# A change to a kernel

A Trainium2 kernel in raw Bass. Each change is traced through the code before it is run; then its result is given, and at the end why.

## The inputs

From the reference program:

~~~python
kernel_name = 'mk_flamingo_gated_d4_seqx_r8_4cd68b'
~~~

The reference program's inputs, by name, type and shape:

~~~text
x: float32 [16, 128, 128]
ctx_1024: float32 [16, 128, 128]
mask_1x1xSxS2_ik0: int32 [1, 1, 128, 128]
g_xattn: float32 [4]
g_ffn: float32 [4]
L0_ffn_Wr: float32 [128, 8]
L0_ffn_Wg: float32 [8, 128, 256]
L0_ffn_Wu: float32 [8, 128, 256]
L0_ffn_Wd: float32 [8, 256, 128]
L1_xattn_hW: float32 [128, 128]
L1_xattn_hb: float32 [128]
L1_xattn_cW: float32 [128, 128]
L1_xattn_cb: float32 [128]
L1_xattn_qW: float32 [128, 128]
L1_xattn_qb: float32 [128]
L1_xattn_kW: float32 [128, 128]
L1_xattn_kb: float32 [128]
L1_xattn_vW: float32 [128, 128]
L1_xattn_vb: float32 [128]
L1_xattn_oW: float32 [128, 128]
L1_xattn_ob: float32 [128]
L1_ffn_router_w: float32 [16, 128]
L1_ffn_bias: float32 [16]
L1_ffn_gate_w: float32 [16, 128, 128]
L1_ffn_up_w: float32 [16, 128, 128]
L1_ffn_down_w: float32 [16, 128, 128]
L1_ffn_sh_gate_w: float32 [128, 256]
L1_ffn_sh_up_w: float32 [128, 256]
L1_ffn_sh_down_w: float32 [256, 128]
L2_xattn_Wq: float32 [128, 128]
L2_xattn_bq: float32 [128]
L2_xattn_Wk: float32 [128, 128]
L2_xattn_bk: float32 [128]
L2_xattn_Wv: float32 [128, 128]
L2_xattn_bv: float32 [128]
L2_xattn_Wo: float32 [128, 128]
L2_xattn_bo: float32 [128]
L2_ffn_slot_init: float32 [64, 128]
L2_ffn_slot_scale: float32 [64, 1]
L2_ffn_w1: float32 [64, 256]
L2_ffn_b1: float32 [64]
L2_ffn_w2: float32 [64, 64]
L2_ffn_b2: float32 [64]
L2_ffn_gru_wih: float32 [384, 128]
L2_ffn_gru_whh: float32 [384, 128]
L2_ffn_gru_bih: float32 [384]
L2_ffn_gru_bhh: float32 [384]
L2_ffn_wv: float32 [128, 128]
L2_ffn_bv: float32 [128]
L2_ffn_wo: float32 [128, 128]
L2_ffn_bo: float32 [128]
L2_ffn_tau: float32 [1]
L3_xattn_w_q: float32 [128, 128]
L3_xattn_b_q: float32 [128]
L3_xattn_w_k: float32 [128, 128]
L3_xattn_b_k: float32 [128]
L3_xattn_w_v: float32 [128, 128]
L3_xattn_b_v: float32 [128]
L3_xattn_w_o: float32 [128, 128]
L3_xattn_b_o: float32 [128]
L3_ffn_gate_w: float32 [32, 128]
L3_ffn_gate_bias: float32 [32]
L3_ffn_w_gate: float32 [32, 64, 128]
L3_ffn_w_up: float32 [32, 64, 128]
L3_ffn_w_down: float32 [32, 128, 64]
L3_ffn_sh_gate: float32 [128, 128]
L3_ffn_sh_up: float32 [128, 128]
L3_ffn_sh_down: float32 [128, 128]
~~~

## The kernel

This version passes the check below. Parts that the changes do not touch are left out, as marked.

~~~python
from contextlib import ExitStack
import numpy as np
import concourse.bass as bass
from concourse import mybir
F32 = mybir.dt.float32
BF16 = mybir.dt.bfloat16
I32 = mybir.dt.int32
F32R = mybir.dt.float32r
ALU = mybir.AluOpType
ACT = mybir.ActivationFunctionType
AX = mybir.AxisListType
P = 128
NB = 16
GB = 4
NG = NB // GB
TG = GB * P
# ... lines 17 to 21 left out
HEADS, DK = 16, 8
HEAD_TILES = 4
COPIES = P // (HEAD_TILES * DK)
VW = 32
# ... lines 26 to 29 left out
MOE = {
# ... lines 31 to 39 left out
LAG = 8
GATES, UPS, ACTIVE, HIDDEN, BROADCAST = 2, 3, 3, LAG + 2, 6
MAIN = (1, 3, 4, 6, 7)
STEP = {p: NG * at for at, p in enumerate(MAIN)}
LAST = NG * len(MAIN)
PIECES = {1: ((0, 4), (4, 8), (8, 12), (12, 16)), 3: ((0, 5), (5, 10), (10, 14), (14, 18)),
# ... lines 46 to 62 left out
    at, n = {}, 0
    for name, (rows, cols) in table.items():
        at[name] = (rows, n, cols)
# ... lines 66 to 73 left out
        self.no, self.n0, self.r0, self.d0, self.k0 = {}, {}, {}, {}, {}
        n = r = d = k = 0
        for at, (p, m) in enumerate(MOE.items()):
# ... lines 77 to 87 left out
        self.eng, self.sem, self.n = eng, sem, 0
    def add(self, instruction):
        instruction.then_inc(self.sem, 1)
        self.n += 1
        return self.n
    def settle(self, n=None):
        self.eng.wait_ge(self.sem, self.n if n is None else n)
# ... lines 95 to 99 left out
def build(nc, small_d, const_d, constb_d, x_d, ctx_d, mask_d, moe_d, out_d, wrow_d):
    with ExitStack() as ctx:
        def sb(name, shape, dt=F32):
            return ctx.enter_context(nc.sbuf_tensor(name, shape, dt))
        def two_views(name, shape):
            with nc.sbuf_tensor(name, shape, F32) as full:
                pass
            return full, sb(name + "_r", shape, F32R)
        sems = {}
        def sem(name):
            if name not in sems:
                sems[name] = ctx.enter_context(nc.semaphore(name))
            return sems[name]
        T = ctx.enter_context(nc.psum_tensor("T", [P, TG], F32))
        Y = ctx.enter_context(nc.psum_tensor("Y", [P, TG], F32))
# ... lines 115 to 121 left out
        WCOLS = max(m["NC"] for m in MOE.values()) * P
        w_hi = [sb(f"{n}_hi", [P, WCOLS], F32R) for n in ("gate", "up")]
        w_raw, w_lo = zip(*[two_views(f"{n}_lo", [P, WCOLS]) for n in ("gate", "up", "down")])
        def S(name, a=0, b=None):
# ... lines 126 to 145 left out
        shared, shared_r = two_views("shared", [P, 29 * TG])
        class Area:
            def __init__(self):
                self.at = 0
            def at_tile(self, i, shape, of=shared):
                self.at = i * TG
                return self.tile(shape, of)
# ... lines 153 to 168 left out
        def norm_stats(st, g, negate=False):
# ... lines 170 to 202 left out
        def norm_act(act, s, h):
            act.wait_ge(sem("xt_ready"), s + 1)
            nc.scalar.copy(xhat_t[h][:], T[:]).then_inc(sem("xhat_t_ready"), 1)
        def result_act(act, p, s):
            act.wait_ge(sem("y_ready"), s + 1)
            if s > 0:
                act.wait_ge(sem("yt_ready"), s)
            nc.scalar.activation(ysb[:], Y[:], ACT.Identity, bias=ybias[:, p:p + 1],
                                 scale=tgate[:, p:p + 1]).then_inc(sem("ysb_ready"), 1)
        def piece(p, q):
            return slice(PIECES[p][q][0] * P, PIECES[p][q][1] * P)
        def weights_hi(act, p, q, k):
            act.wait_ge(sem(f"raw{p}_{q}"), 48 if p == 1 else 32)
            nc.scalar.copy(w_hi[k][:, piece(p, q)], w_raw[k][:, piece(p, q)]).then_inc(sem(f"w_hi{p}"), 1)
        def weights_lo(eng, e, p, q, k, done):
            c = piece(p, q)
            eng.wait_ge(sem(f"w_hi{p}"), 2 * q + k + 1)
            e.tensor_tensor(w_lo[k][:, c], w_raw[k][:, c], w_hi[k][:, c].bitcast(F32), ALU.subtract)\
                .then_inc(sem(done), 1)
        def weights_both(pool, p, q):
            c = piece(p, q)
            pool.wait_ge(sem(f"raw1_{q}"), 96)
            for k in range(2):
# ... lines 226 to 238 stand in the diff
        var0 = sb("var0", [P, NG, GB])
        rstd0 = sb("rstd0", [P, NG, GB])
        OUT0 = (Y, B[4], B[5], Y)
# ... lines 242 to 330 left out
        def p0_pool(pool, power):
            gp = nc.gpsimd
            def power0(g):
                pool.wait_ge(sem("p0_var"), g + 1)
                gp.tensor_tensor(rstd0[:, g, :], var0[:, g, :], minus_half[:], ALU.pow).then_inc(sem("p0_rstd"), 1)
# ... lines 336 to 389 left out
        def setup_dve(dve, st):
# ... lines 391 to 439 left out
            st.settle()
            st.add(v.tensor_scalar(rtau[:], rtau[:], 0.1, None, ALU.add))
            st.settle()
# ... lines 443 to 454 stand in the diff
        SETUP_PE = (4, 6, 12)
        area1 = Area()
        sg = [area1.tile([P, TG]) for i in range(ACTIVE)]
        bcs = [sb(f"bcs{i}", [P, TG])[:] for i in range(BROADCAST)]
        hid_at = area1.at
        hid = [area1.tile([P, TG]) for i in range(HIDDEN)]
        hid_low = [shared_r[:, hid_at + i * TG:hid_at + (i + 1) * TG] for i in range(HIDDEN)]
        x_hi0, x_hi0_r = two_views("x_hi0", [P, TG])
        x_lo0, x_lo0_r = two_views("x_lo0", [P, TG])
        x_hi = [x_hi0_r[:], area1.tile([P, TG], shared_r)]
        x_lo = [x_lo0_r[:], area1.tile([P, TG], shared_r)]
# ... lines 466 to 520 left out
        def route_top2(dve, st, p, g):
# ... lines 522 to 528 left out
            v.tensor_tensor(t["r1"][:], t["vals"][:, :, 0:E], t["m8"][:, :, 0:1].to_broadcast([P, GB, E]),
                            ALU.subtract).then_inc(sem("shifted"), 1)
# ... lines 531 to 582 left out
        def routing(dve, st, p, g):
            return (route_groups if MOE[p]["GK"] else route_top2)(dve, st, p, g)
        class Stream:
            def __init__(self, phases, ride):
                self.groups = [(p, g) for p in phases for g in range(NG)]
                self.first, self.chunks, self.at, self.ride = [], [], {}, {}
                for G, (p, g) in enumerate(self.groups):
                    self.first.append(len(self.chunks))
# ... lines 591 to 601 stand in the diff
                    to = self.groups[G + 1][0] if G < end else None
                    if G == end:
                        table = dict(xt=1, query=3, key=6, value=9, result=LAG + 3) if ride else dict(result=LAG + 2)
                    else:
                        table = dict(xt=1, logits=4, result=LAG + 3, turn=NC - 2 if MOE[to]["GK"] else NC - 3)
                    if (p, g) == (7, 0):
                        table.update(xt=1, logits=6)
                    if (p, g) == (1, 0):
                        table = dict(xt=8, logits=10, turn=NC)
                    for what, i in table.items():
                        self.at[what, self.first[G] + i] = G
                    if G < end:
                        self.at["stats", self.first[G] + NC - 7] = G
                if ride:
                    for g in range(NG):
                        u = self.first[g + 1] + LAG + 4
                        for engine, table in RIDE.items():
                            for d, steps in table.items():
                                for what in steps:
                                    self.ride.setdefault((engine, u + d), []).append((g, what))
            def upper(self, n):
                return B[GATES + n % self.ups]
            def hook(self, what, n):
                return self.at.get((what, n))
            def rides(self, engine, n):
                return self.ride.get((engine, n), ())
            def step(self, G):
                return STEP[self.groups[0][0]] + G
        RIDE = dict(
            pe={1: ("k",), 2: ("v",), 4: ("xt",), 5: ("q",), 6: ("score",), 10: ("turn",), 11: ("av",), 13: ("out",)},
            act={1: ("k",), 3: ("apply",), 4: ("xt",), 5: ("q",), 7: ("exp",), 10: ("turn",)},
            dve={0: ("stats",), 2: ("v",), 6: ("max",), 8: ("norm",), 11: ("add_q",), 13: ("update",)},
# ... lines 634 to 639 stand in the diff
                pe.wait_ge(sem("setup_done"), 1)
                if g:
                    pe.wait_ge(sem("ride_updated"), g)
# ... lines 643 to 677 left out
        def ride_act(act, g, what):
# ... lines 679 to 687 left out
            elif what == "xt":
                act.wait_ge(sem("ride_xt"), g + 1)
                nc.scalar.copy(xr_t, R[:]).then_inc(sem("ride_xhat_t"), 1)
# ... lines 691 to 699 left out
            else:
                act.wait_ge(sem("ride_turned"), g + 1)
                nc.scalar.copy(pt2, R[:]).then_inc(sem("ride_pt"), 1)
# ... lines 703 to 738 left out
        def ride_pool(pool, g, what):
            gp = nc.gpsimd
            if what == "power":
                pool.wait_ge(sem("ride_var"), g + 1)
                gp.tensor_tensor(rstd2[:], var2[:], minus_half[:], ALU.pow).then_inc(sem("ride_rstd"), 1)
                pool.wait_ge(sem("ride_rstd"), g + 1)
                gp.tensor_tensor(offset2[:], neg_mean2[:], rstd2[:], ALU.mult).then_inc(sem("ride_offset"), 1)
# ... lines 746 to 750 left out
        def product(out, w, cols, hi, lo, start=True, stop=True):
# ... lines 752 to 754 left out
        def after_down(eng, p, g, i):
            if i == MOE[p]["NC"] - 1:
                eng.wait_ge(sem("y_ready"), STEP[p] + g + 1)
            else:
                eng.wait_ge(sem("down_mm"), PLACE.d0[p] + g * (MOE[p]["NC"] - 1) + i + 1)
# ... lines 760 to 770 left out
        def x_high_act(act, p):
            act.wait_ge(sem("xhat_t_ready"), STEP[p] + 1)
            nc.scalar.copy(x_hi[0], xhat_t[0][:]).then_inc(sem("x_hi_ready"), 1)
# ... lines 774 to 782 left out
        def turned_act(act, p, g=0):
# ... lines 784 to 787 left out
            nc.scalar.copy(w_row[0:MOE[p]["E"], :], T[0:MOE[p]["E"], :]).then_inc(sem("w_row_ready"), 1)
        def x_low_dve(dve, p):
            dve.wait_ge(sem("x_hi_ready"), PLACE.no[p] + 1)
            nc.vector.tensor_tensor(x_lo[0], xhat_t[0][:], x_hi[0].bitcast(F32), ALU.subtract)\
# ... lines 792 to 794 left out
        def stream_down(pe, run, c):
            G, i = run.chunks[c]
            p, g = run.groups[G]
            m, n0 = MOE[p], run.n0
# ... lines 799 to 802 left out
            for q, (a, _) in enumerate(PIECES[p]):
                if (p, g, i) == (3, 0, a):
                    pe.wait_ge(sem(f"raw_down3_{q}"), 16)
# ... lines 806 to 817 stand in the diff
            if i < m["SHARED"]:
                pe.wait_ge(sem("product_ready"), n0 + c + 1)
            else:
                pe.wait_ge(sem("weighted"), PLACE.r0[p] + g * m["NR"] + i - m["SHARED"] + 1)
            at = i * P
            nc.tensor.matmul(Y[:], w_raw[2][:, at:at + P], hid[(n0 + c) % HIDDEN],
                             start=(i == 0), stop=(i == m["NC"] - 1))\
                .then_inc(sem("down_mm") if i < m["NC"] - 1 else sem("y_ready"), 1)
        def stream_pe(pe, run):
            n0, end = run.n0, len(run.chunks)
            def weights(p, i):
                for q, (a, _) in enumerate(PIECES[p]):
                    if i == a and p == 1 and q >= 2:
                        pe.wait_ge(sem("w_lo1_dve"), 2 * (q - 1))
                    elif i == a:
                        pe.wait_ge(sem(f"w_lo{p}"), 2 * (q + 1))
# ... lines 834 to 854 left out
            for n in range(end + LAG - (REST if run is STREAMS[0] else 0)):
                if n < end:
                    G, i = run.chunks[n]
                    p, g = run.groups[G]
                    if i == 0:
                        pe.wait_ge(sem("x_lo_ready"), PLACE.no[p] + g + 1)
                    if g == 0:
                        weights(p, i)
                    at = i * P
                    if n >= GATES:
                        pe.wait_ge(sem("sg_ready"), n0 + n - GATES + 1)
# ... lines 866 to 872 stand in the diff
                        pe.wait_ge(sem("p0_updated"), 2)
                    product(run.upper(n)[:], 1, slice(at, at + P), x_hi[g % 2], x_lo[g % 2])\
                        .then_inc(sem("upper_mm"), 1)
# ... lines 876 to 927 left out
                if G is not None:
                    p, g = run.groups[G + 1]
# ... lines 930 to 938 left out
        def stream_act(act, run):
            n0 = run.n0
            def apply(s, js):
                act.wait_ge(sem("offset_ready"), s)
                for j in js:
                    ins = nc.scalar.activation(xhat[s % 2][:, j * P:(j + 1) * P], token_tile(s % NG, j), ACT.Identity,
                                               bias=offset[:, j:j + 1], scale=rstd[:, j:j + 1])
                if GB - 1 in js:
# ... lines 947 to 958 stand in the diff
                    result_act(act, run.groups[G - 1][0], run.step(G) - 1)
                act.wait_ge(sem("gated_mm"), n0 + n + 1)
                if n >= ACTIVE:
                    act.wait_ge(sem("product_ready"), n0 + n - ACTIVE + 1)
                nc.scalar.activation(sg[(n0 + n) % ACTIVE], B[n % GATES][:], ACT.Silu).then_inc(sem("sg_ready"), 1)
                if i == LAG - 1 and n - 1 in run.split:
# ... lines 965 to 974 stand in the diff
                elif (p, n) == (7, 4):
                    heads_turned_act(act, 6, NG - 1)
                elif (p, n) == (7, 6):
                    result_act(act, 6, run.step(0) - 1)
                if run is STREAMS[0] and n in (3, 4):
                    apply(run.step(1), (0, 1) if n == 3 else (2, 3))
                for late in (3, 4) if run is STREAMS[0] else ():
                    H = run.hook("stats", n - late)
                    if H is not None and run.step(H) + 2 < LAST:
                        apply(run.step(H) + 2, (0, 1) if late == 3 else (2, 3))
                H = run.hook("xt", n - 1)
                if H is not None and run.step(H) + 1 < LAST:
                    s = run.step(H) + 1
                    norm_act(act, s, s % 2)
                    if H + 1 < len(run.groups):
                        nc.scalar.copy(x_hi[s % 2], T[:]).then_inc(sem("x_hi_ready"), 1)
# ... lines 991 to 993 left out
                for late in (1, 4):
                    H = run.hook("logits", n - late)
                    if H is not None and late == (1 if MOE[run.groups[H + 1][0]]["GK"] else 4):
                        scores_act(act, *run.groups[H + 1])
                H = run.hook("turn", n - 1)
                if H is not None:
                    turned_act(act, *run.groups[H + 1])
                for g, what in run.rides("act", n):
                    ride_act(act, g, what)
                if run is STREAMS[0] and n in SPLIT_ACT:
                    weights_hi(act, 3, *SPLIT_ACT[n])
            if len(run.chunks) - 1 in run.split:
                high(len(run.chunks) - 1)
            if run is STREAMS[1]:
                act.wait_ge(sem("y_ready"), LAST)
                act.wait_ge(sem("yt_ready"), LAST - 1)
                for h in range(2):
                    cols = slice(2 * h * P, 2 * (h + 1) * P)
# ... lines 1012 to 1019 stand in the diff
            for k in range(PLACE.k0[p], PLACE.k0[p] + NG * m["NR"] // m["PER"]):
                LOADED[k] = LOADED.get(k - BROADCAST, 0) + 16 * max(1, P // m["F"])
        def tile_loaded(p, k):
            k += PLACE.k0[p]
            return sem(f"bcs_loaded{k % BROADCAST}"), LOADED[k]
        def moe_sp(sp, p, g, between=None):
            m, k0 = MOE[p], PLACE.no[p]
# ... lines 1027 to 1030 left out
            for r in range(NR // PER):
# ... lines 1032 to 1038 left out
                    for half in range(2):
                        sp.dma_start(to[half * HALF:(half + 1) * HALF, :],
                                     wrow_d[k0 + g, 2 * r + half, :].partition_broadcast(HALF)).then_inc(loaded, 16)
                else:
# ... lines 1043 to 1048 stand in the diff
                    elif step == "upper":
                        sp.wait_ge(sem("upper_mm"), PLACE.n0[1] + 3 * MOE[1]["NC"] + min(PIECES[3][q][1], MOE[1]["NC"]))
                        for w in range(2):
                            sp.dma_start(w_raw[w][:, piece(3, q)], moe_d[3][w][:, piece(3, q)])\
                                .then_inc(sem(f"raw3_{q}"), 16)
                    else:
                        after_down(sp, 1, 3, min(PIECES[3][q][1], MOE[1]["NC"]) - 1)
                        sp.dma_start(w_raw[2][:, piece(3, q)], moe_d[3][2][:, piece(3, q)])\
                            .then_inc(sem(f"raw_down3_{q}"), 16)
        BETWEEN = {(1, 3): {4: (("upper", 0),), 6: (("upper", 1),)},
                   (3, 0): {0: (("upper", 2),), 1: (("down", 0), ("upper", 3)), 3: (("down", 1),),
# ... lines 1060 to 1062 left out
        for p, m in MOE.items():
            for k in range(NG * m["NR"] // m["PER"]):
                FREED[PLACE.k0[p] + k] = PLACE.r0[p] + m["PER"] * (k + 1)
        def stream_pool(pool, run):
            n0 = run.n0
            gp = nc.gpsimd
            def power(s):
                pool.wait_ge(sem("var_ready"), s + 1)
                gp.tensor_tensor(rstd[:], var[:], minus_half[:], ALU.pow).then_inc(sem("rstd_ready"), 1)
                if run is STREAMS[0]:
                    pool.wait_ge(sem("rstd_ready"), s + 2)
                    gp.tensor_tensor(offset[:], neg_mean[:], rstd[:], ALU.mult).then_inc(sem("offset_ready"), 1)
            def apply(s, js):
# ... lines 1076 to 1078 left out
                for j in js:
                    ins = gp.tensor_scalar(xhat[s % 2][:, j * P:(j + 1) * P], token_tile(s % NG, j),
                                           mv[:, j, 0:1], rstd[:, j:j + 1], ALU.subtract, ALU.mult)
# ... lines 1082 to 1085 left out
            for n, (G, i) in enumerate(run.chunks):
                p, g = run.groups[G]
                m = MOE[p]
                if i >= m["SHARED"]:
# ... lines 1090 to 1092 left out
                    if n in run.split:
                        pool.wait_ge(sem("sg_ready"), n0 + n + 1)
                        by_weight = sg[(n0 + n) % ACTIVE]
                    else:
                        pool.wait_ge(sem("product_ready"), n0 + n + 1)
                        by_weight = hid[(n0 + n) % HIDDEN]
# ... lines 1099 to 1110 stand in the diff
                    power(run.step(H) + 2)
                for j in range(GB):
                    H = run.hook("stats", n - 2 - j)
                    if H is not None and run.step(H) + 2 < LAST:
                        apply(run.step(H) + 2, (j,))
                for g, what in run.rides("pool", n):
                    ride_pool(pool, g, what)
                if run is STREAMS[0] and G + 1 == len(run.groups) and 11 <= i < 11 + HEAD_TILES:
                    one_head_pool(pool, 4, 0, 0, (i - 11,))
                if run is STREAMS[0] and n in SPLIT_POOL:
                    weights_lo(pool, gp, 3, *SPLIT_POOL[n], "w_lo3")
        def stream_dve(dve, st, run):
            n0 = run.n0
            st.restart()
            if run is STREAMS[0]:
                norm_stats(st, 1, True)
                pieces = iter(())
            else:
# ... lines 1129 to 1139 stand in the diff
                if i == 0:
                    st.restart()
                if n - 1 in run.split:
                    low(n - 1)
                up = run.upper(n)
                if n in run.split:
                    dve.wait_ge(sem("weighted"), PLACE.r0[p] + g * MOE[p]["NR"] + i - MOE[p]["SHARED"] + 1)
                    dve.wait_ge(sem("upper_mm"), n0 + n + 1)
                    nc.vector.tensor_tensor(up[:], sg[(n0 + n) % ACTIVE], up[:], ALU.mult)\
                        .then_inc(sem("product_ready"), 1)
                else:
                    dve.wait_ge(sem("sg_ready"), n0 + n + 1)
                    dve.wait_ge(sem("upper_mm"), n0 + n + 1)
                    if n >= HIDDEN:
                        before = run.chunks[n - HIDDEN]
                        after_down(dve, *run.groups[before[0]], before[1])
                    nc.vector.tensor_tensor(hid[(n0 + n) % HIDDEN], sg[(n0 + n) % ACTIVE], up[:], ALU.mult)\
# ... lines 1157 to 1170 left out
                H = run.hook("xt", n - 1)
                if H is not None and H + 1 < len(run.groups):
                    h = run.step(H + 1) % 2
                    dve.wait_ge(sem("x_hi_ready"), PLACE.no[run.groups[0][0]] + H + 2)
                    nc.vector.tensor_tensor(x_lo[h], T[:], x_hi[h].bitcast(F32), ALU.subtract)\
                        .then_inc(sem("x_lo_ready"), 1)
                H = run.hook("logits", n - 1)
# ... lines 1178 to 1180 left out
                H = run.hook("result", n)
# ... lines 1182 to 1186 left out
                H = run.hook("stats", n)
                if H is not None and run.step(H) + 2 < LAST:
                    norm_stats(st, (run.step(H) + 2) % NG, run is STREAMS[0])
            if len(run.chunks) - 1 in run.split:
                low(len(run.chunks) - 1)
        def tiles(j):
            return slice(j * P, (j + 1) * P)
        area4 = Area()
        SC, PT, PV = B[0:2], B[2], B[4:6]
        qh = [area4.at_tile(25 + i, [P, TG], shared_r) for i in range(HEAD_TILES)]
        kh = [area4.at_tile(23 + i, [P, TG], shared_r) for i in range(2)]
        k_each = [area4.at_tile(i, [P, HEAD_TILES, TG], shared_r) for i in (15, 9)]
        comp_hi = {"k": area4.at_tile(19, [P, TG], shared_r), "q": area4.at_tile(21, [P, TG], shared_r)}
        comp_lo = {"k": area4.at_tile(20, [P, TG], shared_r), "q": area4.at_tile(22, [P, TG], shared_r)}
        es = [area4.at_tile(13 + i, [P, TG]) for i in range(2)]
        pt = [area4.at_tile(i, [P, TG]) for i in range(2)]
        os = area4.at_tile(2, [P, TG])
        osb = area4.at_tile(5, [P, GB, HEADS, DK])
# ... lines 1205 to 1211 stand in the diff
        def fine_at(h):
            return vh[h][:].rearrange("p (m b) (y z) -> p m (b y) z", b=2, z=2 * DK)[:, :, 0:4:3, :]
        def coarse_at(h, k):
            return vc[h][k * HALF:(k + 1) * HALF].rearrange("p (m b) (y z) -> p m (b y) z", b=2, z=2 * DK)\
                [:, :, 2 * k:2 * k + 6:5, :]
        SCALEH = float(DK) ** -0.5
        QUADS = HEADS // HEAD_TILES
# ... lines 1219 to 1249 left out
        def compact_dve(dve, p, g, kq):
            _, e, _, _ = runs(p)
            dve.wait_ge(sem(f"compact_hi_{kq}"), e + g + 1)
            nc.vector.scalar_tensor_tensor(comp_lo[kq][:], T[:], S(f"b{kq}{p}"), comp_hi[kq].bitcast(F32),
                                           ALU.add, ALU.subtract).then_inc(sem(f"compact_lo_{kq}"), 1)
        def values_bank(p, g):
            return T if p == 4 and g < 2 else Y
# ... lines 1257 to 1269 left out
            ins.then_inc(sem("heads_v_mm"), 1)
        def values_dve(dve, p, g):
            _, e, _, eu = runs(p)
# ... lines 1273 to 1279 stand in the diff
            of = values_bank(p, g)
            if p == 4:
                ins = v.tensor_copy(fine, of[:].rearrange("p (m b d) -> p m b d", b=2, d=DK))
            else:
                half = fine.rearrange("p (j n) b d -> p j n b d", j=GB)
                half_of = of[:, 0:2 * P].rearrange("p (j n b d) -> p j n b d", j=GB, b=2, d=DK)
                for b in range(2):
                    v.tensor_copy(half[:, :, 0:HEADS // 4, b, :], half_of[:, :, :, b, :])
                for k in range(2):
                    ins = v.tensor_copy(
                        coarse_at(g % 2, k)[:, :, :, 0:DK],
                        of[0:HALF, 2 * P:4 * P].rearrange("p (m k b d) -> p m k b d", k=2, b=2, d=DK)[:, :, k, :, :])
# ... lines 1292 to 1302 left out
        def os_act(act, p, q):
# ... lines 1304 to 1308 left out
            nc.scalar.copy(os[:, 0:w], PV[q % 2][:, 0:w]).then_inc(sem("heads_os_ready"), 1)
        def divided_dve(dve, st, p, q):
# ... lines 1311 to 1319 left out
            v.tensor_tensor(dst, back[:, :, 0:DK].rearrange("p (x i) d -> p x i d", i=H8),
                            rden[:, 0:n].rearrange("p (x i) -> p x i", i=H8).unsqueeze(3)
                            .to_broadcast([P, n // H8, H8, DK]), ALU.mult).then_inc(sem("heads_osb_ready"), 1)
# ... lines 1323 to 1341 left out
        def heads_turned_act(act, p, g):
            _, e, _, _ = runs(p)
            act.wait_ge(sem("heads_oT_mm"), e + g + 1)
            nc.scalar.copy(oT[:], T[:]).then_inc(sem("heads_oT_ready"), 1)
        def output_pe(pe, p, g):
            _, e, _, _ = runs(p)
            pe.wait_ge(sem("heads_oT_ready"), e + g + 1)
            nc.tensor.matmul(Y[:], S(f"Wo{p}"), oT[:], start=True, stop=True).then_inc(sem("y_ready"), 1)
# ... lines 1350 to 1353 left out
        S4 = STEP[4]
# ... lines 1355 to 1377 left out
        def heads_pe(pe):
            mm = nc.tensor.matmul
            pe.wait_ge(sem("constb_loaded"), 16)
            def score(u):
# ... lines 1382 to 1390 left out
                else:
                    pe.wait_ge(sem("sg_ready"), len(STREAMS[0].chunks) - 1 + u)
# ... lines 1393 to 1404 left out
            def turn(u):
# ... lines 1406 to 1409 left out
                else:
                    pe.wait_ge(sem("product_ready"), len(STREAMS[0].chunks))
# ... lines 1412 to 1435 left out
            def rows(c):
                if c == 0:
                    pe.wait_ge(sem("x_updated"), S4 - 1)
                elif c + 1 < CYCLES:
                    pe.wait_ge(sem("compact_lo_k"), c + 2)
                else:
                    pe.wait_ge(sem("x_updated"), S4 + c - 1)
                pe.wait_ge(sem("xhat_ready"), S4 + c + 2)
# ... lines 1444 to 1446 left out
            def result(c):
                pe.wait_ge(sem("ysb_ready"), S4 + c)
# ... lines 1449 to 1455 left out
            for n in range(ALL + 3):
# ... lines 1457 to 1461 left out
                if c < CYCLES:
                    at = steps_of(c)
                    p, g = group(c)
                    if t == 4 and 3 <= c < 3 + NG:
                        pe.wait_ge(sem("x_updated"), S4 + c - 1)
# ... lines 1467 to 1473 left out
                    if t == 7 and c > 0:
# ... lines 1475 to 1478 left out
                        elif c == 2:
                            pe.wait_ge(sem("x_updated"), S4 + 1)
# ... lines 1481 to 1483 left out
                    if t == at["key"] and c + 1 < CYCLES:
                        if c:
                            pe.wait_ge(sem("heads_oT_ready"), c)
                        else:
                            pe.wait_ge(sem("xhat_t_ready"), S4 + 2)
# ... lines 1489 to 1499 left out
                    if t == at["value"] and c + 1 < CYCLES:
                        if c == 0:
                            pe.wait_ge(sem("x_updated"), S4)
# ... lines 1503 to 1525 left out
        def heads_act(act):
# ... lines 1527 to 1550 left out
            for n in range(ALL + 3):
# ... lines 1552 to 1565 left out
                if 0 <= u < ALL:
                    w = unit_width(u)
                    act.wait_ge(sem("heads_pt_mm"), u + 1)
                    if u == 0:
                        act.wait_ge(sem("product_ready"), len(STREAMS[0].chunks))
# ... lines 1571 to 1589 left out
        def key_sp(sp, p, g, a):
# ... lines 1591 to 1594 left out
            if q >= 2:
                sp.wait_ge(sem("heads_k_each"), q - 1)
            for k in range(COPIES):
                part = comp_hi["k"] if k % 2 == 0 else comp_lo["k"]
# ... lines 1599 to 1604 stand in the diff
            key_sp(sp, 4, 0, 3)
            query_sp(sp, 4, 0, 3)
            for c in range(1, CYCLES):
# ... lines 1608 to 1616 left out
                if c == 1:
                    sp.wait_ge(sem("y_ready"), S4)
                if c <= NG:
                    q = c - 1
                    for k in range(3):
                        sp.dma_start(w_raw[k][:, piece(7, q)], moe_d[7][k][:, piece(7, q)])\
                            .then_inc(sem(f"raw1_{q}"), 16)
        def one_head_pool(pool, p, g, a, heads=range(HEAD_TILES)):
            _, e, eq, eu = runs(p)
            q = eq + QUADS * g + a
            cols = slice(0, TG, P // width(p, a))
# ... lines 1628 to 1636 left out
        def heads_pool(pool):
# ... lines 1638 to 1642 left out
                nc.gpsimd.tensor_tensor(rstd5[:], var5[:], minus_half[:], ALU.pow).then_inc(sem("rstd5_ready"), 1)
            after_down(pool, 3, NG - 1, HID_EARLY)
            one_head_pool(pool, 4, 0, 1, (0,))
# ... lines 1646 to 1651 stand in the diff
                one_head_pool(pool, *group(c), 3)
                if c >= NG:
                    weights_both(pool, 7, c - NG)
                if c + 1 < CYCLES:
                    one_head_pool(pool, *group(c + 1), 0)
                if c + 2 == CYCLES:
                    power(S4 + CYCLES)
# ... lines 1659 to 1663 left out
        def heads_dve(dve, st):
            v = nc.vector
            def apply(s):
                dve.wait_ge(sem("rstd_ready"), s + 2)
                for j in range(GB):
                    ins = v.tensor_scalar(xhat[s % 2][:, tiles(j)], token_tile(s % NG, j),
                                          mv[:, j, 0:1], rstd[:, j:j + 1], ALU.subtract, ALU.mult)
# ... lines 1671 to 1792 left out
        def slots_act(act, c, t):
            f, old = riding(c), leaving(c)
            if t == 1 and old is not None:
                act.wait_ge(*slots_done("mm", "sv", old))
                nc.scalar.copy(sv5, Z[0:SLOTS, :]).then_inc(sem("slots_act"), 1)
            if t == 2 and f is not None:
                act.wait_ge(*slots_done("mm", "xt", f))
                nc.scalar.copy(xhat_t5, Z[:]).then_inc(sem("slots_act"), 1)
# ... lines 1801 to 1818 left out
            elif t == 14:
                act.wait_ge(*slots_done("mm", "at", f))
                nc.scalar.copy(at5, Y[0:SLOTS, :]).then_inc(sem("slots_act"), 1)
# ... lines 1822 to 1907 left out
        def _(sp):
# ... lines 1909 to 1915 left out
            for q in range(NG):
                for k in range(3):
                    sp.dma_start(w_raw[k][:, piece(1, q)], moe_d[1][k][:, piece(1, q)]).then_inc(sem(f"raw1_{q}"), 16)
# ... lines 1919 to 1929 left out
            for g in range(NG - 1):
                sp.wait_ge(sem("x_updated"), LAST - NG + 1 + g)
                c = slice(g * TG, (g + 1) * TG)
                sp.dma_start(out_d[:, c], X[:, c]).then_inc(sem("stored"), 16)
            for h in range(2):
                sp.wait_ge(sem("last_x"), h + 1)
                c = slice(((NG - 1) * GB + 2 * h) * P, ((NG - 1) * GB + 2 * h + 2) * P)
# ... lines 1937 to 1939 left out
        def _(pool):
            gp = nc.gpsimd
            gp.memset(minus_half[:], -0.5).then_inc(sem("rstd_ready"), 1)
            for p, m in MOE.items():
                t = route[p]
                for part in (t["vals"], t["rep"]) + ((t["gv"], t["grep"]) if m["GK"] else ()):
# ... lines 1946 to 1958 stand in the diff
                gp.tensor_tensor(rstd[:], var[:], minus_half[:], ALU.pow).then_inc(sem("rstd_ready"), 1)
            p0_pool(pool, power)
            for p in range(1, PHASES):
                if p in (1, 7):
                    stream_pool(pool, STREAMS[p // 7])
# ... lines 1964 to 1966 left out
        def _(act):
# ... lines 1968 to 1972 left out
            for p in range(1, PHASES):
                if p in (1, 7):
                    stream_act(act, STREAMS[p // 7])
# ... lines 1976 to 1993 left out
        def _(dve):
            st = Steps(dve, sem("dve_steps"))
            nc.vector.memset(ybias[:], 0.0).then_inc(sem("bias0_ready"), 1)
            dve.wait_ge(sem("lowest_ready"), 10)
# ... lines 1998 to 2015 left out
        at = max((t + 0.5) * 0.5 - 0.5, 0.0)
# ... lines 2017 to 2024 left out
def layout(**inputs):
# ... lines 2026 to 2057 left out
    def chunks(w):
# ... lines 2059 to 2094 left out
~~~

## The check

Each version is built for the chip and then run in the instruction-level simulator with its race detector on. The run must end, and the outputs must be finite and agree with the reference within bounds. A version can fail by a data race, a semaphore race, a deadlock, NaN or inf, wrong values, a read of memory that it has not written, or a refusal by the build. The simulator fills memory that was never written with NaN and refuses most reads of bytes that still belong to an earlier tile. The race detector takes semaphore waits and drains, with what follows from them, as order. Queue order serves between TensorE's matmuls and transposes, except in the row-tile case below; on another engine it does not order a compute instruction's write after an earlier compute instruction's read, whatever the distance. It also counts as data races, when nothing orders them, two engines on one PSUM bank and 32-partition quadrant, reads included; two matmuls from different row tiles of one tiling mode into one bank and quadrant; and two Pool instructions in which different Q7 cores both read or both write the same 16 partitions, the cores being counted from each operand's start partition. A wait on an engine's compute instruction covers its earlier compute instructions. Most reads of SBUF or PSUM bytes last written under another tensor's name are refused, padding included.

## Change 1, to the kernel above

~~~diff
--- before.py
+++ after.py
@@ -226,13 +226,20 @@
                 nc.gpsimd.tensor_copy(w_hi[k][:, c], w_raw[k][:, c]).then_inc(sem(f"w_hi{p}"), 1)
             for k in range(2):
                 weights_lo(pool, nc.gpsimd, p, q, k, f"w_lo{p}")
-        WHOLE, HIGHS = 5, 10
+        WHOLE, HIGHS, USED_UP = {3: 5, 7: 5}, 10, 8
+        SPARE = (24, 25, 26, 27, 28, 15, 16, 17, 18)
         late = Area()
-        down_hi = late.at_tile(15, [P, (MOE[7]["NC"] - WHOLE) * P], shared_r)
-        hid_hi = [late.at_tile(18 + i, [P, TG], shared_r) for i in range(HIGHS)]
-        def down_piece(q):
-            a, b = PIECES[7][q]
-            return slice((a - WHOLE) * P, (b - WHOLE) * P)
+        vc_all, vc_all_r = two_views("vc", [P, 2 * GB * HEADS // 4 * 2 * VW])
+        down_hi = {3: vc_all_r, 7: late.at_tile(15, [P, (MOE[7]["NC"] - WHOLE[7]) * P], shared_r)}
+        DOWN_NO = {3: 0, 7: len(PIECES[3]) - 1}
+        def hid_hi(run, n):
+            home, i = run.high[n]
+            if home == "late":
+                return late.at_tile(i, [P, TG], shared_r)
+            return (w_hi + list(w_lo[0:2]))[i % 4][:, i // 4 * TG:(i // 4 + 1) * TG]
+        def down_piece(p, q):
+            a, b = PIECES[p][q]
+            return slice((a - WHOLE[p]) * P, (b - WHOLE[p]) * P)
         area0 = Area()
         xhat0, sm = ([area0.tile([P, TG]) for g in range(NG)] for _ in range(2))
         mv0 = sb("mv0", [P, NG, GB, 2])
@@ -443,12 +450,9 @@
             st.add(v.reciprocal(rtau[:], rtau[:]))
             yield
             st.add(v.memset(vh[0][:], 0.0))
+            st.settle()
             yield
-            st.add(v.memset(vc[0][:], 0.0))
-            st.settle()
             st.add(v.memset(fine_at(0)[:, :, :, DK], 1.0))
-            for k in range(2):
-                st.add(v.memset(coarse_at(0, k)[:, :, :, DK], 1.0))
             st.settle()
             v.engine_nop().then_inc(sem("setup_done"), 1)
         SETUP_DVE = (2, 4, 6, 12, 14, 16, 17, 18, 19, 20)
@@ -591,11 +595,24 @@
                     self.chunks += [(G, i) for i in range(MOE[p]["NC"])]
                 self.n0 = PLACE.n0[phases[0]]
                 self.ups = UPS if ride else UPS + 1
-                self.split = {}
+                self.split, self.done = {}, 0
                 for n, (G, i) in enumerate(self.chunks):
                     p, g = self.groups[G]
-                    if p == 7 and g > 0 and i >= WHOLE:
+                    if p in WHOLE and g > 0 and i >= WHOLE[p]:
                         self.split[n] = len(self.split) + 1
+                self.high, self.freed, last = {}, {}, {}
+                for n, k in self.split.items():
+                    p, g = self.groups[self.chunks[n][0]]
+                    i = self.chunks[n][1]
+                    if p == 7:
+                        at = ("late", 18 + k % HIGHS)
+                    elif g < NG - 1:
+                        at = ("late", SPARE[k % len(SPARE)])
+                    elif i < USED_UP:
+                        at = ("late", 26 + i - WHOLE[3])
+                    else:
+                        at = ("weights", i - USED_UP)
+                    self.high[n], self.freed[n], last[at] = at, last.get(at), n
                 end = len(self.groups) - 1
                 for G, (p, g) in enumerate(self.groups):
                     NC = MOE[p]["NC"]
@@ -634,6 +651,7 @@
             pool={1: ("power",), 4: ("bias",)},
         )
         STREAMS = (Stream((1, 3), True), Stream((7,), False))
+        STREAMS[1].done = len(STREAMS[0].split)
         def ride_pe(pe, g, what):
             mm = nc.tensor.matmul
             if what == "k":
@@ -806,12 +824,12 @@
             if c in run.split:
                 for q, (a, _) in enumerate(PIECES[p]):
                     if (g, i) == (1, a):
-                        pe.wait_ge(sem("down_lo_ready"), q)
-                at, w = i * P, (i - WHOLE) * P
-                hi, lo = hid_hi[run.split[c] % HIGHS], hid_low[(n0 + c) % HIDDEN]
-                pe.wait_ge(sem("hid_lo_ready"), run.split[c])
-                nc.tensor.matmul(Y[:], down_hi[:, w:w + P], lo, start=False, stop=False)
-                nc.tensor.matmul(Y[:], down_hi[:, w:w + P], hi, start=False, stop=False)
+                        pe.wait_ge(sem("down_lo_ready"), DOWN_NO[p] + q)
+                at, w = i * P, (i - WHOLE[p]) * P
+                hi, lo, w_high = hid_hi(run, c), hid_low[(n0 + c) % HIDDEN], down_hi[p][:, w:w + P]
+                pe.wait_ge(sem("hid_lo_ready"), run.done + run.split[c])
+                nc.tensor.matmul(Y[:], w_high, lo, start=False, stop=False)
+                nc.tensor.matmul(Y[:], w_high, hi, start=False, stop=False)
                 nc.tensor.matmul(Y[:], w_lo[2][:, at:at + P], hi, start=False, stop=(i == m["NC"] - 1))\
                     .then_inc(sem("down_mm") if i < m["NC"] - 1 else sem("y_ready"), 1)
                 return
@@ -866,7 +884,7 @@
                     product(B[n % GATES][:], 0, slice(at, at + P), x_hi[g % 2], x_lo[g % 2])\
                         .then_inc(sem("gated_mm"), 1)
                     if n - run.ups in run.split:
-                        pe.wait_ge(sem("hid_lo_ready"), run.split[n - run.ups])
+                        pe.wait_ge(sem("hid_lo_ready"), run.done + run.split[n - run.ups])
                     elif n >= run.ups:
                         pe.wait_ge(sem("product_ready"), n0 + n - run.ups + 1)
                     elif p == 1 and n == 2:
@@ -947,12 +965,10 @@
                     ins.then_inc(sem("xhat_ready"), 1)
             def high(n):
                 act.wait_ge(sem("product_ready"), n0 + n + 1)
-                k = run.split[n]
-                if k > HIGHS:
-                    freed = next(c for c in run.split if run.split[c] == k - HIGHS)
-                    H, i = run.chunks[freed]
+                if run.freed[n] is not None:
+                    H, i = run.chunks[run.freed[n]]
                     after_down(act, *run.groups[H], i)
-                nc.scalar.copy(hid_hi[k % HIGHS], run.upper(n)[:]).then_inc(sem("hid_hi_ready"), 1)
+                nc.scalar.copy(hid_hi(run, n), run.upper(n)[:]).then_inc(sem("hid_hi_ready"), 1)
             for n, (G, i) in enumerate(run.chunks):
                 p, g = run.groups[G]
                 if i == LAG and G > 0 and n - 2 not in run.split:
@@ -965,10 +981,13 @@
                     result_act(act, run.groups[G - 1][0], run.step(G) - 1)
                 if n - 1 in run.split:
                     high(n - 1)
-                if p == 7 and n in DOWN_ACT:
-                    q = DOWN_ACT[n]
-                    act.wait_ge(sem(f"raw1_{q}"), 96)
-                    nc.scalar.copy(down_hi[:, down_piece(q)], w_raw[2][:, piece(7, q)])\
+                if (p, n) in DOWN_ACT:
+                    q = DOWN_ACT[p, n]
+                    if p == 7:
+                        act.wait_ge(sem(f"raw1_{q}"), 96)
+                    else:
+                        act.wait_ge(sem(f"raw_down3_{q}"), 16)
+                    nc.scalar.copy(down_hi[p][:, down_piece(p, q)], w_raw[2][:, piece(p, q)])\
                         .then_inc(sem("down_hi_ready"), 1)
                 if (p, n) == (1, 1):
                     turned_act(act, 1)
@@ -1012,8 +1031,8 @@
                     nc.scalar.activation(ysb[:, cols], Y[:, cols], ACT.Identity, bias=ybias[:, 7:8],
                                          scale=tgate[:, 7:8]).then_inc(sem("last_ysb"), 1)
         SPLIT_ACT = {57: (0, 0), 58: (0, 1), 62: (1, 0), 63: (1, 1), 66: (2, 0), 67: (2, 1), 69: (3, 0), 70: (3, 1)}
-        DOWN_ACT = {9: 1, 11: 2, 13: 3}
-        DOWN_POOL = {18: 1, 22: 2, 26: 3}
+        DOWN_ACT = {(7, 9): 1, (7, 11): 2, (7, 13): 3, (3, 74): 1, (3, 76): 2, (3, 78): 3}
+        DOWN_POOL = {(7, 18): 1, (7, 22): 2, (7, 26): 3, (3, 83): 1, (3, 87): 2, (3, 91): 3}
         SPLIT_POOL = {n + 1: qk for n, qk in SPLIT_ACT.items()}
         LOADED = {}
         for p, m in MOE.items():
@@ -1043,6 +1062,7 @@
                     sp.dma_start(to, wrow_d[k0 + g, r, :].partition_broadcast(P)).then_inc(loaded, 16)
                 for step, q in (between or {}).get(r, ()):
                     if step == "heads":
+                        after_down(sp, 3, NG - 2, MOE[3]["NC"] - 1)
                         key_sp(sp, 4, 0, 0)
                         query_sp(sp, 4, 0, 0)
                         key_sp(sp, 4, 0, 1)
@@ -1099,12 +1119,12 @@
                     gp.tensor_tensor(by_weight, by_weight,
                                      bcs[(PLACE.k0[p] + r // m["PER"]) % BROADCAST], ALU.mult)\
                         .then_inc(sem("weighted"), 1)
-                if p == 7 and n in DOWN_POOL:
-                    q = DOWN_POOL[n]
-                    c = piece(7, q)
-                    pool.wait_ge(sem("down_hi_ready"), q)
-                    after_down(pool, 7, 0, PIECES[7][q][1] - 1)
-                    gp.tensor_tensor(w_lo[2][:, c], w_raw[2][:, c], down_hi[:, down_piece(q)].bitcast(F32),
+                if (p, n) in DOWN_POOL:
+                    q = DOWN_POOL[p, n]
+                    c = piece(p, q)
+                    pool.wait_ge(sem("down_hi_ready"), DOWN_NO[p] + q)
+                    after_down(pool, p, 0, PIECES[p][q][1] - 1)
+                    gp.tensor_tensor(w_lo[2][:, c], w_raw[2][:, c], down_hi[p][:, down_piece(p, q)].bitcast(F32),
                                      ALU.subtract).then_inc(sem("down_lo_ready"), 1)
                 H = run.hook("stats", n - 1)
                 if H is not None and run.step(H) + 2 < LAST:
@@ -1129,11 +1149,11 @@
                 pieces = iter(())
             setup = setup_dve(dve, st)
             def low(n):
-                dve.wait_ge(sem("hid_hi_ready"), run.split[n])
+                dve.wait_ge(sem("hid_hi_ready"), run.done + run.split[n])
                 H, i = run.chunks[n - HIDDEN]
                 after_down(dve, *run.groups[H], i)
                 nc.vector.tensor_tensor(hid_low[(n0 + n) % HIDDEN], run.upper(n)[:],
-                                        hid_hi[run.split[n] % HIGHS].bitcast(F32), ALU.subtract)\
+                                        hid_hi(run, n).bitcast(F32), ALU.subtract)\
                     .then_inc(sem("hid_lo_ready"), 1)
             for n, (G, i) in enumerate(run.chunks):
                 p, g = run.groups[G]
@@ -1205,7 +1225,7 @@
         oT = area4.at_tile(6, [P, TG])
         oc = area4.at_tile(7, [P, 2, HEADS // 2, DK])
         vh = [sb(f"vh{h}", [P, GB * HEADS, VW]) for h in range(2)]
-        vc = [sb(f"vc{h}", [P, GB * HEADS // 4, 2 * VW]) for h in range(2)]
+        vc = [vc_all[:].rearrange("p (h n d) -> p h n d", h=2, d=2 * VW)[:, h] for h in range(2)]
         mxh = [sb(f"mxh{i}", [P, HEAD_TILES], F32R) for i in range(2)]
         minus_r = sb("minus_r", [P, P], F32R)
         rden = sb("rden", [P, GB * HEADS // 2])
@@ -1273,7 +1293,9 @@
             v = nc.vector
             dve.wait_ge(sem("heads_v_mm"), e + g + 1)
             if e + g == 1:
-                dve.wait_ge(sem("lowest_ready"), 15)
+                dve.wait_ge(sem("lowest_ready"), 12)
+            if e + g == NG:
+                dve.wait_ge(sem("coarse_ready"), 6)
             if e + g >= 2:
                 dve.wait_ge(sem("heads_pv_mm"), NU * (e + g - 1))
             fine = fine_at(g % 2)[:, :, :, 0:DK]
@@ -1599,6 +1621,7 @@
                 sp.dma_start(kh[a % 2][32 * k:32 * (k + 1), :].bitcast(F32), part[32 * a:32 * (a + 1), :].bitcast(F32))\
                     .then_inc(sem(f"heads_k{a % 2}"), 16)
         def heads_sp(sp):
+            after_down(sp, 3, NG - 1, USED_UP - 1)
             query_sp(sp, 4, 0, 1)
             key_sp(sp, 4, 0, 2)
             query_sp(sp, 4, 0, 2)
@@ -1646,6 +1669,14 @@
             power(S4 + 1)
             one_head_pool(pool, 4, 0, 1, (1, 2, 3))
             for c in range(CYCLES):
+                if c == 1:
+                    pool.wait_ge(sem("y_ready"), S4)
+                    for h in range(2):
+                        nc.gpsimd.memset(vc[h][:], 0.0).then_inc(sem("coarse_ready"), 1)
+                    for h in range(2):
+                        pool.wait_ge(sem("coarse_ready"), h + 1)
+                        for k in range(2):
+                            nc.gpsimd.memset(coarse_at(h, k)[:, :, :, DK], 1.0).then_inc(sem("coarse_ready"), 1)
                 one_head_pool(pool, *group(c), 2)
                 if c and c + 1 < CYCLES:
                     power(S4 + c + 1)
@@ -1946,13 +1977,9 @@
                     gp.memset(part[:], LOWEST).then_inc(sem("lowest_ready"), 1)
             gp.memset(ones5[:], 1.0).then_inc(sem("ones_ready5"), 1)
             gp.memset(vh[1][:], 0.0).then_inc(sem("lowest_ready"), 1)
-            gp.memset(vc[1][:], 0.0).then_inc(sem("lowest_ready"), 1)
+            pool.wait_ge(sem("lowest_ready"), 11)
+            gp.memset(fine_at(1)[:, :, :, DK], 1.0).then_inc(sem("lowest_ready"), 1)
             pool.wait_ge(sem("lowest_ready"), 12)
-            gp.memset(fine_at(1)[:, :, :, DK], 1.0).then_inc(sem("lowest_ready"), 1)
-            for k in range(2):
-                pool.wait_ge(sem("lowest_ready"), 13 + k)
-                gp.memset(coarse_at(1, k)[:, :, :, DK], 1.0).then_inc(sem("lowest_ready"), 1)
-            pool.wait_ge(sem("lowest_ready"), 15)
             pool.wait_ge(sem("rstd_ready"), 1)
             def power(s):
                 pool.wait_ge(sem("var_ready"), s + 1)
~~~

### Trace

1. The hunks in order.
- Line 226: `WHOLE` per phase, `USED_UP = 8`, `SPARE` tiles 24-28 and 15-18; `vc_all`/`vc_all_r`; `down_hi[3] = vc_all_r`; `DOWN_NO`; `hid_hi(run, n)` homes in `shared_r`, `w_hi`, `w_lo[0:2]`.
- Line 443: the `vc[0]` memsets leave `setup_dve`; `settle` moves before the `yield`.
- Line 591: phase 3 chunks with g > 0, i >= 5 join `split`; `high`, `freed`.
- Lines 634, 806, 866, 1129: `done` offsets on `hid_lo_ready`, `hid_hi_ready`; `DOWN_NO` on `down_lo_ready`.
- Line 947: `high` waits through `freed`.
- Lines 965, 1012, 1099: phase 3 `down_hi` copies at n = 74, 76, 78; subtractions at n = 83, 87, 91.
- Lines 1043, 1599: `after_down` added on SP.
- Lines 1205, 1273, 1646, 1946: `vc` as views of `vc_all`, memsets moved to `heads_pool`, `coarse_ready`, `lowest_ready` 15 to 12.

2. Chunk numbers. `PIECES` gives NC = 16 for phase 1 and 18 for phase 3. Phase 1 is n = 0..63; phase 3 groups start at 64, 82, 100, 118; the last chunk is 135. Split chunks are 87..99 (k = 1..13), 105..117 (k = 14..26), 123..135 (k = 27..39), so `STREAMS[1].done = 39`. Each split chunk adds one to `hid_hi_ready` and `hid_lo_ready`, and all four waits carry `run.done`. `DOWN_NO[7] = 3` equals the three phase 3 increments of `down_hi_ready` and `down_lo_ready`. The counts agree.

3. Does `down_hi[3]` fit? It needs (18 - 5) * 128 = 1664 columns. `vc_all` has 4096 / VW arithmetic: 2*4*16 = 128, // 4 = 32, * 2 * 32 = 2048 columns, 8192 bytes. The old pair took 2 * 16 * 64 * 4 = 8192 bytes, so there is no growth. The rearrange h = 2, d = 64 gives n = 16, the old shape. Pieces 1..3 map to columns 0:640, 640:1152, 1152:1664.

4. Names on those bytes. ACT writes `vc_all_r`; PE and Pool read `down_hi[3]`, the same name. The memsets of `vc[h][:]` then cover all 2048 columns under `vc_all`, behind `pool.wait_ge(sem("y_ready"), S4)`. With S4 = 8, that increment sits on the last down matmul of group (3, 3); the Trainium skill, page PSUM — Partial Sum Buffer, states that matmuls complete in program order, so every PE read is covered. Pool's own reads are covered through `down_lo_ready`, which PE waited on in group 1.

5. `coarse_ready`. Two zero memsets give 1, 2; the waits 1 and 2 precede the ones for h = 0 and h = 1; the total is 6. `coarse_at(h, 0)` lies on partitions 0..63 and `coarse_at(h, 1)` on 64..127. With cores counted from each start partition, the zero fill of 64..127 uses cores 4..7 and the ones use cores 0..3; the wait `h + 1` orders that pair. The two ones-memsets share no partition. The zero fills of `vc[0]` and `vc[1]` both start at partition 0, so the same cores write the same partitions. DVE waits for 6 at `e + g == NG`, before the first coarse copy, provided `runs(6)` gives e = 4, which is left out. `lowest_ready`: DVE's startup wait of 10 fixes ten route memsets, `vh[1]` is 11, `fine_at(1)` is 12, matching the new waits.

6. `setup_dve` keeps its number of `yield`s, and `settle` still lies between the `vh[0]` memset and the `fine_at(0)` memset.

7. The down weights. ACT's copy waits on `raw_down3_q`, 16. Pool overwrites `w_raw[2]` bytes as `w_lo[2]` after `down_hi_ready` and `after_down(pool, 3, 0, 9 / 13 / 17)`, the last whole reads of each piece. Can this cycle? Taking the down of chunk c at PE trip c + LAG (lines left out), the waits are on chunks 73, 77, 81, issued at trips 81, 85, 89; Pool waits at 83, 87, 91. PE needs the results for chunks 87, 92, 96, at trips 95, 100, 104. No cycle forms. Piece 0 stays under the raw name for i < 5.

8. `SPARE` homes. k % 9 cycles over nine tiles; chunk 96 (k = 10) reuses the tile of chunk 87. `high(96)` runs at ACT step 97 and waits for down(87) at PE trip 95, which needs ACT only up to earlier steps. Across groups, k = 14 (chunk 105, tile 15) follows k = 5 (chunk 91). That down also covers DVE's read, since PE waited on `hid_lo_ready`. Are tiles 15..18 and 24..28 free? `area1` takes `sg` 0..2, `hid` 3..12, `x_hi[1]` 13, `x_lo[1]` 14. The ride buffers (`xr_t`, `pt2`) are placed in lines left out. Nine free tiles around a gap of 19..23 leave that point untestable here.

9. The last group. Chunks 123, 124, 125 (i = 5, 6, 7) take tiles 26, 27, 28. Last users: k % 9 = 2, 3, 4 gives k = 20, 21, 22, chunks 111..113, recorded in `last` under the same key. These tiles are `qh[1..3]`. `heads_sp` now waits `after_down(sp, 3, 3, 7)` before `query_sp(sp, 4, 0, 1)`. The early "heads" step writes tiles 23..25 at most by its names and now waits `y_ready` 7, the end of group (3, 2), the last `SPARE` user of 24, 25.

10. Pool's `one_head_pool(pool, 4, 0, 0, ...)` at i = 11..14 of the last group, with `k_each[0]` on tiles 15..18. Those tiles were read by downs of k = 23..26 (chunks 114..117). At n = 129 Pool waits `sg_ready` for chunk 129, which follows `gated_mm` at trip 129, after down(117) at trip 125. The order holds through semaphores.

11. The weight homes. i = 8..17 gives index 0..9: tensor index % 4, columns 0:512 (0..3), 512:1024 (4..7), 1024:1536 (8, 9). `freed` is None for all ten. Does ACT overwrite weights that PE still reads? `high(n)` waits `product_ready` n + 1, which follows `upper_mm` n + 1, so weight chunks up to i are consumed. Columns 0:512 are chunks 0..3 (first write at i = 8), 512:1024 are chunks 4..7 (i = 12), 1024:1536 are chunks 8..11 (i = 16). All are used up, and this is the last group of phase 3. Writes and reads use the float32r names; `WCOLS` is at least 2304.

12. Who overwrites those homes next? The phase 7 DMAs into `w_raw` wait `y_ready` S4, after the last down read. `weights_both` writes `w_hi` behind `raw1_q` 96, downstream of that wait.

13. PSUM. In split chunks DVE writes `up`, ACT reads it after `product_ready`, DVE reads after `hid_hi_ready`, and PE rewrites it after `hid_lo_ready`. With `ups = 3` in this stream, upper(n) waits for low(n - 3), done at DVE step n - 2 after `high(n - 3)` at ACT step n - 2, which needs PE only up to trip n - 2. No cycle. The split matmuls have `start=False` at i >= 5, after the `start` at i = 0. `result_act` placement: at i = 8, n - 2 is split, so the first site is skipped; the second fires at i = 7 with n - 1 split, once per group.

14. Stream tail. The first loop ends `REST` trips short, so the last downs are issued by later code, left out; `low(135)` and `high(135)` are emitted after their loops. `after_down(pool, 3, NG - 1, HID_EARLY)` counts `down_mm`, whose increments per chunk are unchanged.

15. Weighing. No printed line yields a fault. The open points are the ride tiles, the heads-phase writers of `hid` tiles, and `SHARED` for phase 3, mostly in omitted lines; a fault there would most likely show as a race or a name refusal. The riskiest new access is ACT's write into the gate and up weight tensors, closed by `act.wait_ge(sem("product_ready"), n0 + n + 1)`. The forecast is a pass.

Verdict before the run: it passes the check (chance of passing: 62 in 100).

### Result

The version failed with a data race.

~~~text
RaceCondition: Serialization hazard (Pool instruction with Q7 core 4 writing SBUF partitions 64-79 then Pool instruction with Q7 core 0 writing SBUF partitions 64-79): the earlier instruction is Pool instruction #222 and engine Pool is only synchronized with Pool instructions through #221 when the current instruction issues; two Q7 cores both reading, or both writing, the same 16 SBUF partitions at the same time can corrupt data and hang the Pool engine (seen on trn2 hardware). Make the Pool engine wait for the earlier instruction's completion before it issues the current one.
Earlier instruction:
I-1526 :  PL Memset out=[dt.float32@vc_set+1024:[[2048, 128], [1, 1024]]] mode=Const constant=0  update:S[coarse_ready]++1
Current instruction:
I-1529 :  PL Memset out=[dt.float32@vc_set+131112:[[2048, 64], [128, 8], [80, 2]]] mode=Const constant=1065353216  update:S[coarse_ready]++1
~~~

## Trying a fix

The message pairs two Pool memsets. The earlier, #222, zero-fills `vc[1]` (offset 1024, 128 partitions), so core 4 serves partitions 64-79. The current one, at offset 131112 = 64 * 2048 + 40, is `coarse_at(0, 1)`; it starts at partition 64, so core 0 writes partitions 64-79. For h = 0 the added `pool.wait_ge(sem("coarse_ready"), h + 1)` waits for 1, which covers only `vc[0]`, #221. Step 5 paired each ones-memset only with its own half. Disjoint columns do not help: the hazard goes by partitions. Both zero fills must finish before any ones. The same slip follows the block: `one_head_pool`, likely from partition 0, would write partitions 64-127 with cores 4-7 behind ones written by cores 0-3. The removed setup code ended in a wait; a wait for all 6 restores that.

~~~diff
--- before.py
+++ after.py
@@ -1674,8 +1674,9 @@
                     for h in range(2):
                         nc.gpsimd.memset(vc[h][:], 0.0).then_inc(sem("coarse_ready"), 1)
+                    pool.wait_ge(sem("coarse_ready"), 2)
                     for h in range(2):
-                        pool.wait_ge(sem("coarse_ready"), h + 1)
                         for k in range(2):
                             nc.gpsimd.memset(coarse_at(h, k)[:, :, :, DK], 1.0).then_inc(sem("coarse_ready"), 1)
+                    pool.wait_ge(sem("coarse_ready"), 6)
                 one_head_pool(pool, *group(c), 2)
                 if c and c + 1 < CYCLES:
~~~

The wait for 2 covers both zero fills, and the wait for 6 covers all four ones-memsets before other Pool work. Among the ones, the same cores serve the same partitions. The total stays 6, and every awaited increment comes from an earlier Pool memset, so no deadlock is added. The remaining risk is a second fault later in the heads phase or in phase 7, which the stopped run may not have reached; a pass is likelier. Chance of passing: 85 in 100.

The patched version passed the check.

The run confirms that the two waits together close the hazard and that no later fault shows; the patched version was not run on a chip. The patch cures the fault. No run tested the wait for 6 alone, and its need rests on left-out lines of `one_head_pool`. "Both zero fills must finish before any ones" is too wide: `coarse_at(0, 0)` meets no foreign core, so its wait on the second fill is spare order.

## Why change 1 failed

The deciding rule comes from the check and the message: different Q7 cores, counted from each operand's start partition, may not write the same 16 partitions unordered, whatever the columns. In the passing kernel `vc[0]` was filled on DVE, and the wait on `lowest_ready` for 12 covered both Pool fills, of `vh[1]` and `vc[1]`. The message says the hazard was seen on trn2.

The trace in hindsight. Step 5 reached the lines and the rule, then closed too early: "the wait `h + 1` orders that pair." It took each ones memset to conflict only with the fill of its own `vc[h]`, a pairing by bytes, while both fills span all 128 partitions. Listing issue order shows it: fill 0, fill 1, wait for 1, ones on 0..63, ones on 64..127. In the startup block that the change cut down, the waits 12, 13, 14 and 15 left no earlier Pool memset of that block unawaited before a ones memset or at its end. No step compared those waits with the new ones, nor looked at the `one_head_pool` that follows. Step 15's "No printed line yields a fault" is therefore false. Step 2's "all four waits carry `run.done`" is a miscount, without bearing on this fault: the diff puts `run.done` in three waits. The patched version restores both kinds of wait.

To carry over. When Pool instructions are added or moved, compare each operand with those of the other Pool instructions that no wait orders with it, reads with reads and writes with writes: look for the same 16 partitions served by different cores, counted from each start partition, whatever tensor half or columns the operands cover. Set the new semaphore counts against the waits of the block that was removed.
